# A change to a kernel

A Trainium2 kernel in Tile. Each change is traced through the code before it is run; then its result is given, and at the end why.

## The inputs

From the reference program:

~~~python
kernel_name = 'mk_conv_attn_hybrid_d4_conv_nchw256_880e36'
~~~

The reference program's inputs, by name, type and shape:

~~~text
x: float32 [2, 256, 48, 48]
L0_conv_ln_g: float32 [256]
L0_conv_ln_b: float32 [256]
L0_conv_pos_scale: float32 [1]
L0_conv_in_proj_w: float32 [1024, 256]
L0_conv_out_proj_w: float32 [256, 512]
L0_conv_conv_w_f: float32 [512, 4]
L0_conv_conv_b_f: float32 [512]
L0_conv_xproj_w_f: float32 [48, 512]
L0_conv_dtproj_w_f: float32 [512, 16]
L0_conv_dtproj_b_f: float32 [512]
L0_conv_A_log_f: float32 [512, 16]
L0_conv_D_f: float32 [512]
L0_conv_conv_w_b: float32 [512, 4]
L0_conv_conv_b_b: float32 [512]
L0_conv_xproj_w_b: float32 [48, 512]
L0_conv_dtproj_w_b: float32 [512, 16]
L0_conv_dtproj_b_b: float32 [512]
L0_conv_A_log_b: float32 [512, 16]
L0_conv_D_b: float32 [512]
L1_conv_Wqkv: float32 [256, 768]
L1_conv_bqkv: float32 [768]
L1_conv_dw_w: float32 [256, 1, 3, 3]
L1_conv_dw_b: float32 [256]
L1_conv_Wproj: float32 [256, 256]
L1_conv_bproj: float32 [256]
L1_conv_bn1_g: float32 [256]
L1_conv_bn1_b: float32 [256]
L1_conv_bn1_m: float32 [256]
L1_conv_bn1_v: float32 [256]
L1_conv_alpha1: float32 [1]
L1_conv_Wfc1: float32 [256, 2048]
L1_conv_bfc1: float32 [2048]
L1_conv_Wfc2: float32 [2048, 256]
L1_conv_bfc2: float32 [256]
L1_conv_bn2_g: float32 [256]
L1_conv_bn2_b: float32 [256]
L1_conv_bn2_m: float32 [256]
L1_conv_bn2_v: float32 [256]
L1_conv_alpha2: float32 [1]
L2_attn_W_embed: float32 [3, 768, 256]
L2_attn_b_embed: float32 [3, 768]
L2_attn_W_out: float32 [256, 768]
L2_attn_b_out: float32 [256]
L2_ffn_W_gat: float32 [256, 16]
L2_ffn_att_src: float32 [4, 4]
L2_ffn_att_dst: float32 [4, 4]
L2_ffn_b_gat: float32 [16]
L2_ffn_ln_gamma: float32 [16]
L2_ffn_ln_beta: float32 [16]
L2_ffn_W1: float32 [4, 256, 512]
L2_ffn_b1: float32 [4, 512]
L2_ffn_W2: float32 [4, 512, 256]
L2_ffn_b2: float32 [4, 256]
L2_ffn_edge_index: int32 [2, 1048576]
L3_attn_q_weight: float32 [256, 256]
L3_ffn_gate_w: float32 [256, 8]
L3_ffn_gate_b: float32 [8]
L3_ffn_w1: float32 [8, 256, 1024]
L3_ffn_b1: float32 [8, 1024]
L3_ffn_w2: float32 [8, 1024, 256]
L3_ffn_b2: float32 [8, 256]
~~~

## The kernel

This version passes the check below. Parts that the changes do not touch are left out, as marked.

~~~python
from contextlib import ExitStack
import numpy as np
import concourse.bass as bass
import concourse.tile as tile
from concourse import bass_isa, mybir
from concourse._compat import with_exitstack
from concourse.masks import make_identity
F32 = mybir.dt.float32
I32 = mybir.dt.int32
BF16 = mybir.dt.bfloat16
AF = mybir.ActivationFunctionType
ALU = mybir.AluOpType
AX = mybir.AxisListType
PSUM = bass.MemoryType.PSUM
DRAM = bass.MemoryType.DRAM
P = 128
NB, C, HH, WW = 2, 256, 48, 48
L = HH * WW
T = NB * L
NT = T // P
W = 384
NCH = L // W
# ... lines 23 to 36 left out
class Env:
    def __init__(self, ctx, tc, p):
        nc = self.nc = tc.nc
        self.tc, self.p, self.n_pools = tc, p, 0
        const = ctx.enter_context(tc.tile_pool(name="const", bufs=1))
        self.const = const
        self.dram = ctx.enter_context(tc.tile_pool(name="dram", bufs=1, space=DRAM))
        self.vec = const.tile([P, _NV], F32, name="vec")
        nc.sync.dma_start(self.vec, p["vecs"])
        self.ident = const.tile([P, P], F32, name="ident")
        make_identity(nc, self.ident)
# ... lines 48 to 54 left out
        self.xres = const.tile([P, 2, T], F32, name="xres")
# ... lines 56 to 58 left out
    def v(self, name, a=0, n=None):
        off, w = _VOFF[name]
        n = w - a if n is None else n
        return self.vec[:, off + a : off + a + n]
def bc(ap, shape, axis):
    return ap.unsqueeze(axis).to_broadcast(shape)
def layernorm(E, wp, ps, src, dst, eps, tag="ln"):
# ... lines 66 to 70 left out
    nc.vector.tensor_tensor(dst, src, bc(mp, [P, 2, w], 1), ALU.subtract)
# ... lines 72 to 77 left out
    nc.scalar.activation(rs, vp, AF.Sqrt, bias=E.eps[eps])
    nc.vector.reciprocal(rs, rs)
    nc.vector.tensor_tensor(dst, dst, bc(rs, [P, 2, w], 1), ALU.mult)
def load_x(E):
    xin = E.p["x"].rearrange("b (k p) n -> p b k n", p=P)
    for b in range(NB):
        for c in range(NCH):
            E.nc.sync.dma_start(
                E.xres[:, :, b * L + c * W : b * L + (c + 1) * W],
                xin[:, b, :, c * W : (c + 1) * W],
            )
@with_exitstack
def layer0(ctx, E):
# ... lines 91 to 104 stand in the diff
        w_dt[s] = big.tile([16, 512], F32, name=f"w_dt{s}")
        nc.sync.dma_start(w_dt[s], p[f"dtproj_wT_{s}"])
# ... lines 107 to 127 stand in the diff
    def project(b, c):
        cs = slice(c * W, (c + 1) * W)
        hc = up.tile([P, 2, W], F32, tag="h", name="h")
        layernorm(E, up, ps, E.xres[:, :, b * L + c * W : b * L + (c + 1) * W], hc, 1e-5, "mm")
        pos = up.tile([P, 2, W], F32, tag="pos", name="pos")
        nc.sync.dma_start(pos, p["pos"].rearrange("(k p) n -> p k n", p=P)[:, :, cs])
        for k in range(2):
            nc.scalar.activation(
                pos[:, k, :], pos[:, k, :], AF.Identity, bias=E.v("ln_b", k, 1), scale=E.v("pos_scale")
            )
            nc.vector.scalar_tensor_tensor(
# ... lines 139 to 145 stand in the diff
                for k in range(2):
# ... lines 147 to 160 stand in the diff
                w_cv[s][:, j, :], E.ident, E.v(f"conv_w_{s}", j, 1), None, ALU.mult
            )
    def before_scan(b, s, c):
        fwd = s == "f"
        t0 = c * W
        if (b, s) not in w_cv:
            taps(s)
            w_cv[b, s] = w_cv[s]
        xw = up.tile([P, DB, W + 3], F32, tag="xw", name="xw")
        nc.sync.dma_start(xw, xi_d[b][:, :, t0 + (0 if fwd else 3) : t0 + W + (3 if fwd else 6)])
        xs = wp.tile([P, DB, W], F32, tag="xs", name="xs", bufs=1)
        for d in range(DB):
            px = ps.tile([P, W], F32, tag="mm", name="px")
            for k in range(4):
                o = k if fwd else 3 - k
                nc.tensor.matmul(
                    px, lhsT=w_cv[s][:, d * 4 + k, :], rhs=xw[:, d, o : o + W],
                    start=k == 0, stop=k == 3,
# ... lines 179 to 184 stand in the diff
                pj, lhsT=w_x[s][:, d, :], rhs=xs[:, d, :], start=d == 0, stop=d == DB - 1
            )
        pr = wp.tile([48, W], F32, tag="pr", name="pr")
        nc.scalar.copy(pr, pj)
        bcd = dr.tile([48, W], F32, tag="bcd", name="bcd")
        nc.sync.dma_start(bcd[16:48, :], pr[16:48, :])
        dt = wp.tile([P, DB, W], F32, tag="dt", name="dt")
        ex = up.tile([P, DB, W], F32, tag="ex", name="ex")
        for d in range(DB):
            pd = ps.tile([P, W], F32, tag="mm", name="pd")
            nc.tensor.matmul(
                pd, lhsT=w_dt[s][:, d * P : (d + 1) * P], rhs=pr[0:16, :],
                start=True, stop=True,
            )
            nc.scalar.activation(ex[:, d, :], pd, AF.Abs, bias=E.v(f"dt_b_{s}", d, 1))
            nc.scalar.activation(dt[:, d, :], pd, AF.Relu, bias=E.v(f"dt_b_{s}", d, 1))
# ... lines 201 to 274 stand in the diff
                nc.tensor.matmul(
                    po, lhsT=w_out[:, d, m * P : (m + 1) * P], rhs=y[:, d, :],
                    start=d == 0, stop=d == DB - 1,
                )
            xr = E.xres[:, m, b * L + t0 : b * L + t0 + W]
            nc.vector.tensor_tensor(xr, xr, po, ALU.add)
    order = []
    for b in range(NB):
        order += [(b, "f", i, i) for i in range(NCH)] + [(b, "b", i, NCH - 1 - i) for i in range(NCH)]
    ahead = {i: (0, i + 2) for i in range(NCH - 2)} | {NCH + i: (1, i) for i in range(NCH)}
# ... lines 285 to 287 left out
    for i, (_, _, step, _) in enumerate(order):
# ... lines 289 to 294 left out
        scan(step, *now)
def same_block(E, wp, out, bits, value):
    nc = E.nc
    row = wp.tile([P, P], I32, tag="sb_row", name="sb_row")
    nc.gpsimd.iota(row, pattern=[[0, P]], base=0, channel_multiplier=1)
    nc.vector.tensor_single_scalar(row, row, bits, ALU.logical_shift_right)
    col = wp.tile([P, P], I32, tag="sb_col", name="sb_col")
    nc.gpsimd.iota(col, pattern=[[1, P]], base=0, channel_multiplier=0)
    nc.vector.tensor_single_scalar(col, col, bits, ALU.logical_shift_right)
    nc.vector.tensor_tensor(out, row, col, ALU.is_equal)
    nc.vector.tensor_scalar(out, out, value, None, ALU.mult)
@with_exitstack
def layer1(ctx, E):
    nc, tc, p = E.nc, E.tc, E.p
    HD, NTB = 32, L // P
    big = ctx.enter_context(tc.tile_pool(name="l1big", bufs=1))
    wp = ctx.enter_context(tc.tile_pool(name="l1w", bufs=2))
    wqkv = big.tile([P, 2, 768], F32, name="wqkv")
    nc.sync.dma_start(wqkv, p["Wqkv"].rearrange("(k p) m -> p k m", p=P))
    bkv = big.tile([P, 512], F32, name="bkv")
    nc.sync.dma_start(bkv, p["bqkv"][C:].partition_broadcast(P))
    wproj = big.tile([P, 2, C], F32, name="wproj")
    nc.sync.dma_start(wproj, p["Wproj"].rearrange("(k p) m -> p k m", p=P))
    wfc1 = big.tile([P, 2, 2048], F32, name="wfc1")
    nc.sync.dma_start(wfc1, p["Wfc1"].rearrange("(k p) m -> p k m", p=P))
    wfc2 = big.tile([P, 16, C], F32, name="wfc2")
    nc.sync.dma_start(wfc2, p["Wfc2"].rearrange("(k p) m -> p k m", p=P))
    gmat = big.tile([P, P], F32, name="gmat")
    same_block(E, wp, gmat, 3, 1.0 / 8)
    hmask = big.tile([P, P], F32, name="hmask")
    same_block(E, wp, hmask, 5, HD**-0.5)
    sc, of = {}, {}
    for j in "12":
        sc[j] = big.tile([P, 2], F32, name=f"sc{j}")
        of[j] = big.tile([P, 2], F32, name=f"of{j}")
        nc.scalar.activation(sc[j], E.v(f"bn{j}_v"), AF.Sqrt, bias=E.eps[1e-5])
# ... lines 331 to 333 left out
        nc.vector.tensor_tensor(of[j], E.v(f"bn{j}_b"), of[j], ALU.subtract)
        nc.vector.tensor_scalar(sc[j], sc[j], E.v(f"alpha{j}"), None, ALU.add)
    xn = big.tile([P, 2, L], F32, name="xn")
    q = big.tile([P, 2, L], F32, name="q")
    img = big.tile([P, 2, HH + 2, WW + 2], F32, name="img")
    nc.gpsimd.memset(img, 0.0)
    RW = W // WW
    for b in range(NB):
        xb = E.xres[:, :, b * L : (b + 1) * L]
        with (
            tc.tile_pool(name=f"l1ps{b}", bufs=2, space=PSUM) as ps,
            tc.tile_pool(name=f"l1ctx{b}", bufs=1, space=PSUM) as psc,
        ):
# ... lines 347 to 372 left out
                    pq = ps.tile([P, W], F32, tag="mm", name="pq")
# ... lines 374 to 383 left out
                pk = ps.tile([P, 512], F32, tag="mm", name="pk")
# ... lines 385 to 402 left out
                    pi = ps.tile([P, W], F32, tag="mm", name="pi")
# ... lines 404 to 410 left out
            for c in range(NCH):
# ... lines 412 to 428 left out
                    pp = ps.tile([P, W], F32, tag="mm", name="pp")
# ... lines 430 to 441 left out
                hid = wp.tile([P, 16, W], F32, tag="hid", name="hid")
                for f in range(16):
                    pf = ps.tile([P, W], F32, tag="mm", name="pf")
# ... lines 445 to 465 left out
def normalize_tokens(E, xn, eps=1e-5):
    tc = E.tc
    with (
        tc.tile_pool(name=f"lnw{E.uid()}", bufs=2) as wp,
        tc.tile_pool(name=f"lnp{E.uid()}", bufs=4, space=PSUM) as ps,
# ... lines 471 to 475 left out
def layer2_attn(ctx, E):
# ... lines 477 to 480 left out
    scale = C**-0.5
    big = ctx.enter_context(tc.tile_pool(name="l2big", bufs=1))
    xn = big.tile([P, 2, T], F32, name="xn")
    gm = big.tile([P, NH, 2, 2 * C], F32, name="gm")
    ub = big.tile([P, NH, 4], F32, name="ub")
    with (
        tc.tile_pool(name="l2wt", bufs=2) as wts,
        tc.tile_pool(name="l2wps", bufs=2, space=PSUM) as ps,
# ... lines 489 to 512 left out
    wp = ctx.enter_context(tc.tile_pool(name="l2w", bufs=2))
    ps = ctx.enter_context(tc.tile_pool(name="l2ps", bufs=3, space=PSUM))
    pss = ctx.enter_context(tc.tile_pool(name="l2pss", bufs=2, space=PSUM))
    for b in range(NB):
# ... lines 517 to 520 left out
            tp = ps.tile([P, C], F32, tag="mm", name="tp")
# ... lines 522 to 524 left out
        for h in range(NH):
# ... lines 526 to 529 left out
                    pq = ps.tile([P, HW2], F32, tag="mm", name="pq")
# ... lines 531 to 537 left out
            for t in range(ST):
# ... lines 539 to 551 left out
                nc.scalar.activation(
                    pr.rearrange("p (g w) -> p g w", g=2), sp[:, :, :HW2], AF.Exp,
                    bias=mx, scale=scale, accum_out=sm,
# ... lines 555 to 558 left out
                    tp = ps.tile([P, 3, P], F32, tag="mm", name="tp")
# ... lines 560 to 569 left out
                    po = ps.tile([P, HW2], F32, tag="mm", name="po")
# ... lines 571 to 576 left out
            for m in range(2):
                for g in range(2):
                    o = t0 + h * S + g * HW2
                    py = ps.tile([P, HW2], F32, tag="mm", name="py")
                    for k in range(2):
                        nc.tensor.matmul(
                            py, lhsT=gm[:, h, k, C + m * P : C + (m + 1) * P],
# ... lines 584 to 592 left out
class Edges:
    NL, SLOT, FIRST, NO = 16, 64, 16, 64
    FLAG = 0x10000000
    def __init__(self, ctx, E):
        nc, tc = E.nc, E.tc
        self.EP = EP = E.p["g_edge_index"].shape[1] // P
        keep = ctx.enter_context(tc.tile_pool(name="gkept", bufs=1))
        self.slots = keep.tile([P, self.NL, self.SLOT], F32, name="slots")
# ... lines 601 to 603 left out
        self.iota = keep.tile([P, P], I32, name="iota")
# ... lines 605 to 609 left out
    def sort(self, E, wp, ps):
        nc, tc, p = E.nc, E.tc, E.p
        NL, SLOT, FIRST, EP = self.NL, self.SLOT, self.FIRST, self.EP
        SB = EP // NL
        rest = wp.tile([P, self.NR], F32, tag="rest", name="rest", bufs=1)
        src, dst = (p["g_edge_index"][r].rearrange("(q f) -> q f", q=P) for r in range(2))
        nc.gpsimd.iota(self.iota, pattern=[[1, P]], base=0, channel_multiplier=0)
# ... lines 617 to 636 left out
        for r in range(SLOT // 8):
            for j in range(NL):
                part = rest[:, j * SB : (j + 1) * SB]
# ... lines 640 to 645 left out
        for out, a, b in ((some, 0, FIRST), (more, FIRST, SLOT)):
            part = self.slots[:, :, a:b]
# ... lines 648 to 666 left out
    def count_last(self, E, wp, ps):
# ... lines 668 to 670 left out
        GC = 32
# ... lines 672 to 674 left out
        for g in range(n // GC):
            gs = slice(g * GC, (g + 1) * GC)
            field = wp.tile([P, GC], I32, tag="field", name="field")
            lo = wp.tile([P, GC], F32, tag="lo", name="lo")
            hi = wp.tile([P, GC], F32, tag="hi", name="hi")
# ... lines 680 to 687 left out
            for j in range(GC):
                ol = wp.tile([P, P], BF16, tag="ol16", name="ol16", bufs=4)
# ... lines 690 to 695 left out
def target_maxima(E, edges, t_src, taken, best):
# ... lines 697 to 701 left out
    with (
        tc.tile_pool(name="gmax", bufs=1) as wp,
        tc.tile_pool(name="gmaxps", bufs=2, space=PSUM) as ps,
    ):
# ... lines 706 to 708 left out
        with tc.For_i(0, n_taken, 1):
# ... lines 710 to 712 left out
            ids = wp.tile([P, QW], F32, tag="ids", name="ids")
            ids_i = wp.tile([P, QW], I32, tag="ids_i", name="ids_i")
            for q in range(NT // QT):
# ... lines 716 to 718 left out
                with tc.For_i(0, EP, 1) as j:
# ... lines 720 to 727 left out
                    nc.gpsimd.indirect_dma_start(
                        out=gs, out_offset=None, in_=t_src[:, :],
                        in_offset=bass.IndirectOffsetOnAxis(ap=sidx, axis=0),
# ... lines 731 to 754 left out
def add_edges(E, pools, keys, t_src, t_dst, lo_row, hi_row, fp):
    nc = E.nc
    H, X, F, HI = 4, 4, 20, NT
    GQ = 8
# ... lines 759 to 764 left out
    part_i = ip.tile([P, n], I32, tag="part_i", name="part_i")
    lo = ip.tile([P, n], F32, tag="lo", name="lo")
    hi = ip.tile([P, n], F32, tag="hi", name="hi")
# ... lines 768 to 771 left out
    for q in range(n // GQ):
        gs = cp.tile([P, GQ, F], F32, tag="gs", name="gs")
        gd = cp.tile([P, GQ, 2 * H], F32, tag="gd", name="gd")
        for j in range(GQ):
            o = q * GQ + j
            nc.gpsimd.indirect_dma_start(
                out=gs[:, j, :], out_offset=None, in_=t_src[:, :],
                in_offset=bass.IndirectOffsetOnAxis(ap=sidx[:, o : o + 1], axis=0),
            )
            nc.gpsimd.indirect_dma_start(
                out=gd[:, j, :], out_offset=None, in_=t_dst[:, :],
                in_offset=bass.IndirectOffsetOnAxis(ap=didx[:, o : o + 1], axis=0),
# ... lines 784 to 789 left out
        rows = cp.tile([P, GQ, F], F32, tag="rows", name="rows", bufs=2)
# ... lines 791 to 799 left out
        for j in range(GQ):
            o = q * GQ + j
            ol = cp.tile([P, P], F32, tag="ol", name="ol", bufs=4)
# ... lines 803 to 813 left out
def graph_scores(E, xn, g, edges):
    nc, tc, p = E.nc, E.tc, E.p
    H, X, F, HI = 4, 4, 20, NT
    DUMMY = T
    with ExitStack() as ctx:
        keep = ctx.enter_context(tc.tile_pool(name="gkeep", bufs=1))
# ... lines 820 to 825 left out
        with (
            tc.tile_pool(name="gnode", bufs=1) as wp,
            tc.tile_pool(name="gnps", bufs=2, space=PSUM) as ps,
        ):
# ... lines 830 to 839 left out
            half = NT // 2
            for g2 in range(2):
                hp = ps.tile([P, half, H * X], F32, tag="hp", name="hp")
# ... lines 843 to 913 left out
        with (
            tc.tile_pool(name="goi", bufs=1) as ip,
            tc.tile_pool(name="goc", bufs=8) as cp,
            tc.tile_pool(name="gops", bufs=1, space=PSUM) as ps,
# ... lines 918 to 924 left out
        with (
            tc.tile_pool(name="gloop", bufs=1) as ip,
            tc.tile_pool(name="gcol", bufs=2) as cp,
            tc.tile_pool(name="gps", bufs=1, space=PSUM) as ps,
        ):
            with tc.For_i(0, n_rounds, 1):
# ... lines 931 to 933 left out
                for j in range(NP):
                    part = rest[:, j * 1024 : (j + 1) * 1024]
# ... lines 936 to 942 left out
        with tc.tile_pool(name="gsc", bufs=1) as wp:
# ... lines 944 to 993 left out
def layer2_ffn(ctx, E, edges):
    nc, tc, p = E.nc, E.tc, E.p
    NX, FT = 4, 4
    big = ctx.enter_context(tc.tile_pool(name="l2fbig", bufs=1))
    xn = big.tile([P, 2, T], F32, name="xn")
    w1 = big.tile([P, NX, 2, 512], F32, name="w1")
    w2 = big.tile([P, NX, FT, C], F32, name="w2")
# ... lines 1001 to 1003 left out
    b2 = big.tile([NX, C], F32, name="b2")
# ... lines 1005 to 1013 left out
    wp = ctx.enter_context(tc.tile_pool(name="l2fw", bufs=2))
    ps = ctx.enter_context(tc.tile_pool(name="l2fps", bufs=2, space=PSUM))
    pso = ctx.enter_context(tc.tile_pool(name="l2fpo", bufs=2, space=PSUM))
    for i in range(0, NT, 4):
        tp = ps.tile([NX, 512], F32, tag="mm", name="tp")
# ... lines 1019 to 1021 left out
    for c in range(T // W):
# ... lines 1023 to 1028 left out
        for e in range(NX):
            gp = ps.tile([P, W], F32, tag="gp", name="gp")
            nc.tensor.matmul(gp, lhsT=sel[:, e, :], rhs=gT[:, cs], start=True, stop=True)
            hid = wp.tile([P, FT, W], F32, tag="hid", name="hid")
            for f in range(FT):
                ph = ps.tile([P, W], F32, tag="mm", name="ph")
# ... lines 1035 to 1041 left out
            for m in range(2):
                for f in range(FT):
                    nc.tensor.matmul(
                        po[m], lhsT=w2[:, e, f, m * P : (m + 1) * P], rhs=hid[:, f, :],
                        start=False, stop=e == NX - 1 and f == FT - 1,
# ... lines 1047 to 1050 left out
def layer3_attn(ctx, E):
    nc, tc, p = E.nc, E.tc, E.p
    MT = L // P
    big = ctx.enter_context(tc.tile_pool(name="l3big", bufs=1))
    xn = big.tile([P, 2, T], F32, name="xn")
    wq = big.tile([P, 2, C], F32, name="wq")
    nc.sync.dma_start(wq, p["q_weight"].rearrange("(k p) m -> p k m", p=P))
    normalize_tokens(E, xn)
    qT = big.tile([P, 2, L], F32, name="qT")
    wp = ctx.enter_context(tc.tile_pool(name="l3w", bufs=3))
    tok = ctx.enter_context(tc.tile_pool(name="l3tok", bufs=2))
    ps = ctx.enter_context(tc.tile_pool(name="l3ps", bufs=4, space=PSUM))
    pso = ctx.enter_context(tc.tile_pool(name="l3po", bufs=2, space=PSUM))
    for b in range(NB):
        t0 = b * L
        xtok = tok.tile([P, MT, C], F32, tag="xtok", name="xtok")
        for i in range(MT):
            tp = ps.tile([P, C], F32, tag="mm", name="tp")
            for k in range(2):
                nc.tensor.transpose(
                    tp[:, k * P : (k + 1) * P], xn[:, k, t0 + i * P : t0 + (i + 1) * P], E.ident
                )
            nc.vector.tensor_copy(xtok[:, i, :], tp)
        for c in range(NCH):
            for m in range(2):
                pq = ps.tile([P, W], F32, tag="mm", name="pq")
                for k in range(2):
                    nc.tensor.matmul(
                        pq, lhsT=wq[:, k, m * P : (m + 1) * P],
                        rhs=xn[:, k, t0 + c * W : t0 + (c + 1) * W], start=k == 0, stop=k == 1,
                    )
                nc.scalar.copy(qT[:, m, c * W : (c + 1) * W], pq)
        for c in range(NCH):
            po = [pso.tile([P, W], F32, tag=f"po{m}", name=f"po{m}") for m in range(2)]
            for i in range(MT):
                sp = ps.tile([P, W], F32, tag="mm", name="sp")
                for k in range(2):
                    nc.tensor.matmul(
                        sp, lhsT=xn[:, k, t0 + i * P : t0 + (i + 1) * P],
# ... lines 1090 to 1093 left out
                for m in range(2):
                    nc.tensor.matmul(
                        po[m], lhsT=xtok[:, i, m * P : (m + 1) * P], rhs=at,
# ... lines 1097 to 1099 left out
                xr = E.xres[:, m, t0 + c * W : t0 + (c + 1) * W]
                nc.vector.tensor_tensor(xr, xr, po[m], ALU.add)
@with_exitstack
def layer3_ffn(ctx, E):
    nc, tc, p = E.nc, E.tc, E.p
    NX, FT, CAP = 8, 8, 720
# ... lines 1106 to 1120 stand in the diff
        w2 = wts.tile([P, FT, C], F32, tag="w2", name="w2")
        nc.sync.dma_start(w2, p["m_w2"][e].rearrange("(k p) m -> p k m", p=P))
        b2 = wts.tile([P, C], F32, tag="b2", name="b2")
        nc.sync.dma_start(b2, p["m_b2"][e].partition_broadcast(P))
        return w1, w2, b2
# ... lines 1126 to 1141 stand in the diff
        lp = ps.tile(full, F32, name="lp")
        for i in range(NT):
            for k in range(2):
                nc.tensor.matmul(
                    lp[:, i, :], lhsT=xn[:, k, i * P : (i + 1) * P], rhs=gw[:, k, :],
                    start=k == 0, stop=k == 1,
                )
        pb = wp.tile(full, F32, name="pb")
        nc.vector.tensor_tensor(pb, lp, bc(gb, full, 1), ALU.add)
        red = wp.tile([P, NT], F32, name="red")
        nc.vector.tensor_reduce(red, pb, AX.X, ALU.max)
        nc.vector.tensor_tensor(pb, pb, bc(red, full, 2), ALU.subtract)
        nc.scalar.activation(pb, pb, AF.Exp)
# ... lines 1155 to 1165 stand in the diff
        )
        idx = wp.tile([P, NT], F32, name="idx")
# ... lines 1168 to 1181 stand in the diff
        nc.tensor.matmul(tp, lhsT=ones, rhs=oh, start=True, stop=True)
        tot = wp.tile(full, F32, name="tot")
        nc.vector.tensor_copy(tot, tp)
        run = wp.tile(full, F32, name="run")
        for e in range(NX):
            nc.vector.tensor_tensor_scan(
                run[:, :, e], ones[:, :NT], tot[:, :, e], 0.0, ALU.mult, ALU.add
            )
        nc.vector.tensor_tensor(run, run, tot, ALU.subtract)
        nc.vector.tensor_tensor(run, run, pp, ALU.add)
        nc.vector.tensor_tensor(run, run, oh, ALU.mult)
# ... lines 1193 to 1220 stand in the diff
        tc.tile_pool(name="l3xps", bufs=2, space=PSUM) as ps,
    ):
        for e in range(NX):
# ... lines 1224 to 1232 stand in the diff
                    tp = ps.tile([P, HC], F32, tag="tp", name="tp")
                    for j in range(JT // 2):
                        nc.tensor.transpose(
                            tp[:, j * JP : (j + 1) * JP],
                            xe[:, g * (JT // 2) + j, k * P : (k + 1) * P], E.ident[:JP, :JP],
                        )
                    nc.vector.tensor_copy(xT[:, k, g * HC : (g + 1) * HC], tp)
            hid = wp.tile([P, FT, CAP], F32, tag="hid", name="hid")
            for f in range(FT):
                for g in range(2):
                    gs = slice(g * HC, (g + 1) * HC)
                    ph = ps.tile([P, HC], F32, tag="ph", name="ph")
                    for k in range(2):
                        nc.tensor.matmul(
                            ph, lhsT=w1[:, k, f * P : (f + 1) * P], rhs=xT[:, k, gs],
                            start=k == 0, stop=k == 1,
                        )
# ... lines 1250 to 1291 stand in the diff
    out = E.p["out"].rearrange("b (k p) n -> p b k n", p=P)
    for b in range(NB):
        for c in range(NCH):
            E.nc.sync.dma_start(
                out[:, b, :, c * W : (c + 1) * W],
                E.xres[:, :, b * L + c * W : b * L + (c + 1) * W],
            )
@with_exitstack
def hybrid_kernel(ctx: ExitStack, tc: tile.TileContext, p: dict):
    E = Env(ctx, tc, p)
# ... lines 1302 to 1304 left out
    with ExitStack() as kept:
        edges = Edges(kept, E)
        with (
            tc.tile_pool(name="gedge", bufs=2) as wp,
            tc.tile_pool(name="gedps", bufs=1, space=PSUM) as ps,
# ... lines 1310 to 1317 left out
def _pos_table():
# ... lines 1319 to 1322 left out
    return np.concatenate([np.sin(s), np.cos(s)], axis=0).astype(f)
def lay_out(i):
# ... lines 1325 to 1328 left out
    def one(a):
        return np.broadcast_to(np.asarray(a).reshape(1, 1), (P, 1))
    l0, l1 = "L0_conv_", "L1_conv_"
    v = {
        "pos_scale": one(i[l0 + "pos_scale"]), "ln_g": cols(i[l0 + "ln_g"]), "ln_b": cols(i[l0 + "ln_b"]),
        "bq": cols(np.asarray(i[l1 + "bqkv"])[:C]), "dw_w": cols(np.asarray(i[l1 + "dw_w"]).reshape(C, 9)),
        "alpha1": one(i[l1 + "alpha1"]), "alpha2": one(i[l1 + "alpha2"]),
# ... lines 1336 to 1343 left out
    a = {"vecs": np.concatenate([v[n] for n, _ in _VEC], axis=1)}
    a["x"] = np.asarray(i["x"]).reshape(NB, C, L)
    a["pos"] = _pos_table()
    a["in_proj_wT"] = np.asarray(i[l0 + "in_proj_w"]).T
    a["out_proj_wT"] = np.asarray(i[l0 + "out_proj_w"]).T
    for s in "fb":
        a[f"xproj_wT_{s}"] = np.asarray(i[f"{l0}xproj_w_{s}"]).T
        a[f"dtproj_wT_{s}"] = np.asarray(i[f"{l0}dtproj_w_{s}"]).T
# ... lines 1352 to 1375 left out
~~~

## The check

Each version is built for the chip and then run in the instruction-level simulator with its race detector on. The run must end, and the outputs must be finite and agree with the reference within bounds. A version can fail by a data race, a semaphore race, a deadlock, NaN or inf, wrong values, a read of memory that it has not written, or a refusal by the build. The simulator fills memory that was never written with NaN and refuses most reads of bytes that still belong to an earlier tile. Tile gives a tile its slot at its first write; tiles of one tag take their slots in the order in which the code first writes them, while other ready work may be reordered; a deadlock over slots is found when the kernel is built. The race detector takes semaphore waits and drains, with what follows from them, as order. Queue order serves between TensorE's matmuls and transposes, except in the row-tile case below; on another engine it does not order a compute instruction's write after an earlier compute instruction's read, whatever the distance. It also counts as data races, when nothing orders them, two engines on one PSUM bank and 32-partition quadrant, reads included; two matmuls from different row tiles of one tiling mode into one bank and quadrant; and two Pool instructions in which different Q7 cores both read or both write the same 16 partitions, the cores being counted from each operand's start partition. A wait on an engine's compute instruction covers its earlier compute instructions. Most reads of SBUF or PSUM bytes last written under another tensor's name are refused, padding included.

## Change 1, to the kernel above

~~~diff
--- before.py
+++ after.py
@@ -91,14 +91,13 @@
     nc, tc, p = E.nc, E.tc, E.p
     NS, DB = 16, 4
     GN = 4
-    GP = (1, 3)
     big = ctx.enter_context(tc.tile_pool(name="l0big", bufs=1))
     dr = ctx.enter_context(tc.tile_pool(name="l0d", bufs=2, space=DRAM))
     w_in = big.tile([P, 2, 1024], F32, name="w_in")
     nc.sync.dma_start(w_in, p["in_proj_wT"].rearrange("(k p) m -> p k m", p=P))
     w_out = big.tile([P, DB, C], F32, name="w_out")
     nc.sync.dma_start(w_out, p["out_proj_wT"].rearrange("(k p) m -> p k m", p=P))
-    w_x, w_dt, nega, w_d = {}, {}, {}, {}
+    w_x, w_dt, nega = {}, {}, {}
     for s in "fb":
         w_x[s] = big.tile([P, DB, 48], F32, name=f"w_x{s}")
         nc.sync.dma_start(w_x[s], p[f"xproj_wT_{s}"].rearrange("(k p) m -> p k m", p=P))
@@ -107,21 +106,22 @@
         nega[s] = big.tile([P, DB * NS], F32, name=f"nega{s}")
         nc.scalar.activation(nega[s], E.v(f"A_log_{s}"), AF.Exp)
         nc.vector.tensor_scalar(nega[s], nega[s], -1.0, None, ALU.mult)
-        w_d[s] = big.tile([P, DB, P], F32, name=f"w_d{s}")
-        for d in range(DB):
-            nc.vector.tensor_scalar(w_d[s][:, d, :], E.ident, E.v(f"D_{s}", d, 1), None, ALU.mult)
     state = big.tile([P, DB, NS], F32, name="state")
     wp = ctx.enter_context(tc.tile_pool(name="l0w", bufs=2))
     up = ctx.enter_context(tc.tile_pool(name="l0u", bufs=1))
-    psh = ctx.enter_context(tc.tile_pool(name="l0ps_h", bufs=3, space=PSUM))
+    psh = ctx.enter_context(tc.tile_pool(name="l0ps_h", bufs=1, space=PSUM))
     ps = ctx.enter_context(tc.tile_pool(name="l0ps_s", bufs=1, space=PSUM))
     psy = ctx.enter_context(tc.tile_pool(name="l0ps_y", bufs=1, space=PSUM))
-    xi_d, sz_d, yf_d = [], [], []
+    NPAIR = 3
+    pairs = psh.tile([P, NPAIR, 2, W], F32, name="pairs")
+    xi_d, z_d, yf_d = [], [], []
+    one = up.tile([P, 1], F32, name="one")
+    nc.vector.memset(one, 1.0)
     edge = up.tile([P, DB, 3], F32, name="edge")
     nc.vector.memset(edge, 0.0)
     for b in range(NB):
         xi_d.append(E.dram.tile([P, DB, L + 6], F32, name=f"xi_d{b}"))
-        sz_d.append(E.dram.tile([P, NCH, DB, W], F32, name=f"sz_d{b}"))
+        z_d.append(E.dram.tile([P, NCH, DB, W], F32, name=f"z_d{b}"))
         yf_d.append(E.dram.tile([P, NCH, DB, W], F32, name=f"yf_d{b}"))
         nc.sync.dma_start(xi_d[b][:, :, 0:3], edge)
         nc.sync.dma_start(xi_d[b][:, :, L + 3 : L + 6], edge)
@@ -139,7 +139,6 @@
                 hc[:, k, :], hc[:, k, :], E.v("ln_g", k, 1), pos[:, k, :], ALU.mult, ALU.add
             )
         for half in range(2):
-            out = up.tile([P, DB, W], F32, tag="xz", name="xz")
             for m in range(DB):
                 px = ps.tile([P, W], F32, tag="mm", name="px")
                 o = (half * DB + m) * P
@@ -147,14 +146,17 @@
                     nc.tensor.matmul(
                         px, lhsT=w_in[:, k, o : o + P], rhs=hc[:, k, :], start=k == 0, stop=k == 1
                     )
-                nc.scalar.copy(out[:, m, :], px)
-            if half:
-                nc.scalar.activation(out, out, AF.Silu)
-                nc.sync.dma_start(sz_d[b][:, c], out)
-            else:
-                nc.sync.dma_start(xi_d[b][:, :, 3 + c * W : 3 + (c + 1) * W], out)
-    w_cv = {}
+                out = wp.tile([P, W], F32, tag="xz", name="xz")
+                nc.scalar.copy(out, px)
+                if half:
+                    nc.sync.dma_start(z_d[b][:, c, m], out)
+                else:
+                    nc.sync.dma_start(xi_d[b][:, m, 3 + c * W : 3 + (c + 1) * W], out)
+    w_cv, w_d = {}, {}
     def taps(s):
+        w_d[s] = up.tile([P, DB, P], F32, tag="w_d", name="w_d")
+        for d in range(DB):
+            nc.vector.tensor_scalar(w_d[s][:, d, :], E.ident, E.v(f"D_{s}", d, 1), None, ALU.mult)
         w_cv[s] = up.tile([P, DB * 4, P], F32, tag="w_cv", name="w_cv")
         for j in range(DB * 4):
             nc.vector.tensor_scalar(
@@ -179,6 +181,11 @@
                 )
             nc.scalar.activation(xs[:, d, :], px, AF.Identity, bias=E.v(f"conv_b_{s}", d, 1))
         nc.scalar.activation(xs, xs, AF.Silu)
+        sz = None
+        if not fwd:
+            sz = up.tile([P, DB, W], F32, tag="sz", name="sz")
+            nc.sync.dma_start(sz, z_d[b][:, c])
+            nc.scalar.activation(sz, sz, AF.Silu)
         pj = ps.tile([48, W], F32, tag="mm", name="pj")
         for d in range(DB):
             nc.tensor.matmul(
@@ -201,74 +208,76 @@
         nc.scalar.activation(ex, ex, AF.Exp, scale=-1.0)
         dtu = wp.tile([P, DB, W], F32, tag="dtu", name="dtu")
         ln = up.tile([P, DB, W], F32, tag="y", name="ln")
-        nc.vector.tensor_scalar(dtu, ex, 1.0, None, ALU.add)
+        nc.scalar.activation(dtu, ex, AF.Identity, bias=one)
         nc.scalar.activation(ln, dtu, AF.Ln)
-        nc.vector.tensor_scalar(dtu, dtu, -1.0, None, ALU.add)
-        nc.vector.tensor_tensor(ex, ex, dtu, ALU.subtract)
+        nc.vector.scalar_tensor_tensor(ex, dtu, -1.0, ex, ALU.add, ALU.subtract)
         nc.vector.tensor_tensor(dt, dt, ln, ALU.add)
-        nc.vector.tensor_tensor(dt, dt, ex, ALU.add)
+        nc.vector.tensor_tensor(dt, dt, ex, ALU.subtract)
         nc.gpsimd.tensor_tensor(dtu, dt, xs, ALU.mult)
-        return b, s, c, xs, dt, dtu, bcd
-    def scan(step, b, s, c, xs, dt, dtu, bcd):
+        return b, s, c, xs, dt, dtu, bcd, sz
+    used = 0
+    def scan(step, b, s, c, xs, dt, dtu, bcd, sz):
+        nonlocal used
         fwd = s == "f"
         t0 = c * W
-        yp = [psy.tile([P, W], F32, tag=f"y{d}", name=f"yp{d}") for d in range(DB)]
+        edge = W - 1 if fwd else 0
+        y = up.tile([P, DB, W], F32, tag="y", name="y")
         if not fwd:
             yf = up.tile([P, DB, W], F32, tag="yf", name="yf")
             nc.sync.dma_start(yf, yf_d[b][:, c])
-            sz = up.tile([P, DB, W], F32, tag="sz", name="sz")
-            nc.sync.dma_start(sz, sz_d[b][:, c])
-        for d in range(DB):
-            nc.tensor.matmul(
-                yp[d], lhsT=w_d[s][:, d, :], rhs=xs[:, d, :], start=True, stop=False
-            )
-        for g in range(NS // GN):
-            bb = wp.tile([P, GN, W], F32, tag="bb", name="bb")
-            nc.sync.dma_start(bb, bcd[16 + g * GN : 16 + (g + 1) * GN, :].partition_broadcast(P))
-            cc = wp.tile([P, GN, W], F32, tag="cc", name="cc")
-            nc.sync.dma_start(cc, bcd[32 + g * GN : 32 + (g + 1) * GN, :].partition_broadcast(P))
-            for d in range(DB):
-                db = wp.tile([P, GN, W], F32, tag="db", name="db")
-                nc.gpsimd.tensor_tensor(
-                    db, bc(dtu[:, d, :], [P, GN, W], 1), bb, ALU.mult
+        def states(d, n, to, db):
+            nonlocal used
+            da = pairs[:, used % NPAIR]
+            used += 1
+            to = da if to is None else to
+            for j in range(2):
+                nc.scalar.activation(
+                    da[:, j], dt[:, d, :], AF.Exp,
+                    scale=nega[s][:, d * NS + n + j : d * NS + n + j + 1],
                 )
-                for j in range(GN):
-                    n = g * GN + j
-                    on_pool = j in GP
-                    hs = psh.tile([P, W], F32, tag="hs", name="hs")
-                    nc.scalar.activation(
-                        hs, dt[:, d, :], AF.Exp,
-                        scale=nega[s][:, d * NS + n : d * NS + n + 1],
-                    )
-                    to = wp.tile([P, W], F32, tag="ho", name="ho") if on_pool else hs
-                    init = 0.0 if step == 0 else state[:, d, n : n + 1]
-                    if fwd:
-                        nc.vector.tensor_tensor_scan(to, hs, db[:, j], init, ALU.mult, ALU.add)
-                        last = to[:, W - 1 : W]
-                    else:
-                        nc.vector.tensor_tensor_scan(
-                            to[:, ::-1], hs[:, ::-1], db[:, j, ::-1], init, ALU.mult, ALU.add
+                init = 0.0 if step == 0 else state[:, d, n + j : n + j + 1]
+                if fwd:
+                    nc.vector.tensor_tensor_scan(to[:, j], da[:, j], db[:, j], init, ALU.mult, ALU.add)
+                else:
+                    nc.vector.tensor_tensor_scan(
+                        to[:, j, ::-1], da[:, j, ::-1], db[:, j, ::-1], init, ALU.mult, ALU.add
+                    )
+            if step < NCH - 1:
+                nc.scalar.copy(state[:, d, n : n + 2], to[:, :, edge])
+            return to
+        for half in range(2):
+            ds = range(half * 2, half * 2 + 2)
+            yp = {d: psy.tile([P, W], F32, tag=f"y{d % 2}", name=f"yp{d % 2}") for d in ds}
+            for g in range(NS // GN):
+                bb = wp.tile([P, GN, W], F32, tag="bb", name="bb")
+                nc.sync.dma_start(bb, bcd[16 + g * GN : 16 + (g + 1) * GN, :].partition_broadcast(P))
+                cc = wp.tile([P, GN, W], F32, tag="cc", name="cc")
+                nc.sync.dma_start(cc, bcd[32 + g * GN : 32 + (g + 1) * GN, :].partition_broadcast(P))
+                for d in ds:
+                    db = wp.tile([P, GN, W], F32, tag="db", name="db")
+                    nc.gpsimd.tensor_tensor(db, bc(dtu[:, d, :], [P, GN, W], 1), bb, ALU.mult)
+                    n = g * GN
+                    ho = wp.tile([P, 2, W], F32, tag="ho", name="ho")
+                    states(d, n, ho, db[:, 0:2])
+                    hp = wp.tile([P, 2, W], F32, tag="hp", name="hp")
+                    nc.gpsimd.tensor_tensor(hp, ho, cc[:, 0:2], ALU.mult)
+                    hs = states(d, n + 2, None, db[:, 2:4])
+                    hv = wp.tile([P, 2, W], F32, tag="hv", name="hv")
+                    nc.vector.tensor_tensor(hv, hs, cc[:, 2:4], ALU.mult)
+                    for j, h in enumerate((hv[:, 0], hv[:, 1], hp[:, 0], hp[:, 1])):
+                        nc.tensor.matmul(
+                            yp[d], lhsT=E.ident, rhs=h, start=g == 0 and j == 0, stop=False
                         )
-                        last = to[:, 0:1]
-                    if step < NCH - 1:
-                        nc.scalar.copy(state[:, d, n : n + 1], last)
-                    hc = wp.tile([P, W], F32, tag="hc", name="hc", bufs=4)
-                    (nc.gpsimd if on_pool else nc.vector).tensor_tensor(
-                        hc, to, cc[:, j, :], ALU.mult
-                    )
-                    nc.tensor.matmul(
-                        yp[d], lhsT=E.ident, rhs=hc, start=False, stop=fwd and n == NS - 1
-                    )
-        y = up.tile([P, DB, W], F32, tag="y", name="y")
+            for d in ds:
+                nc.tensor.matmul(yp[d], lhsT=w_d[s][:, d, :], rhs=xs[:, d, :], start=False, stop=fwd)
+                if fwd:
+                    nc.scalar.copy(y[:, d, :], yp[d])
+                else:
+                    nc.tensor.matmul(yp[d], lhsT=E.ident, rhs=yf[:, d, :], start=False, stop=True)
+                    nc.vector.tensor_tensor(y[:, d, :], yp[d], sz[:, d, :], ALU.mult)
         if fwd:
-            for d in range(DB):
-                nc.scalar.copy(y[:, d, :], yp[d])
             nc.sync.dma_start(yf_d[b][:, c], y)
             return
-        for d in range(DB):
-            nc.tensor.matmul(yp[d], lhsT=E.ident, rhs=yf[:, d, :], start=False, stop=True)
-        for d in range(DB):
-            nc.vector.tensor_tensor(y[:, d, :], yp[d], sz[:, d, :], ALU.mult)
         for m in range(2):
             po = ps.tile([P, W], F32, tag="mm", name="po")
             for d in range(DB):
@@ -1106,15 +1115,22 @@
     JT = 6
     JP = CAP // JT
     HC = CAP // 2
+    NJ = NX * JT
     FMAX = 3.4028234663852886e38
     keep = ctx.enter_context(tc.tile_pool(name="l3keep", bufs=1))
     wts = ctx.enter_context(tc.tile_pool(name="l3wt", bufs=2))
-    buf = E.dram.tile([NX * CAP, C], F32, name="buf")
-    ybuf = E.dram.tile([NX * CAP, C], F32, name="ybuf")
+    xt_d = E.dram.tile([T, C], F32, name="xt_d")
+    ybuf = E.dram.tile([NX * CAP + 1, C], F32, name="ybuf")
     full = [P, NT, NX]
-    share = keep.tile([P, NT], F32, name="share")
-    put = keep.tile([P, NT], I32, name="put")
     get = keep.tile([P, NT], I32, name="get")
+    token = keep.tile([JP, NJ], I32, name="token")
+    share_s = keep.tile([JP, NJ], F32, name="share_s")
+    limit = keep.tile([P, 2, C], F32, name="limit")
+    nc.vector.memset(limit[:, 0, :], 1e4)
+    nc.vector.memset(limit[:, 1, :], -1e4)
+    zero = keep.tile([1, C], F32, name="zero")
+    nc.vector.memset(zero, 0.0)
+    nc.sync.dma_start(ybuf[NX * CAP : NX * CAP + 1, :], zero)
     def weights(e):
         w1 = wts.tile([P, 2, FT * P], F32, tag="w1", name="w1")
         nc.sync.dma_start(w1, p["m_w1"][e].rearrange("(k p) m -> p k m", p=P))
@@ -1126,16 +1142,28 @@
     ready = weights(0)
     with ExitStack() as gate:
         wp = gate.enter_context(tc.tile_pool(name="l3gate", bufs=1))
-        zero = wp.tile([P, 9, C], F32, name="zero")
-        nc.gpsimd.memset(zero, 0.0)
-        for z in range(5):
-            rows = NX * CAP // 5
-            nc.sync.dma_start(buf[z * rows : (z + 1) * rows, :].rearrange("(q r) d -> q r d", q=P), zero)
+        tk = gate.enter_context(tc.tile_pool(name="l3tok", bufs=3))
         gw = wp.tile([P, 2, NX], F32, name="gw")
         nc.sync.dma_start(gw, p["m_gate_w"].rearrange("(k p) e -> p k e", p=P))
         gb = wp.tile([P, NX], F32, name="gb")
         nc.sync.dma_start(gb, p["m_gate_b"].partition_broadcast(P))
         xn = wp.tile([P, 2, T], F32, name="xn")
+        ids_i = wp.tile([P, P], I32, name="ids_i")
+        nc.gpsimd.iota(ids_i, pattern=[[1, P]], base=0, channel_multiplier=0)
+        ids = wp.tile([P, P], F32, name="ids")
+        nc.vector.tensor_copy(ids, ids_i)
+        part_i = wp.tile([P, 1], I32, name="part_i")
+        nc.gpsimd.iota(part_i, pattern=[[0, 1]], base=0, channel_multiplier=1)
+        part = wp.tile([P, 1], F32, name="part")
+        nc.vector.tensor_copy(part, part_i)
+        upto = wp.tile([P, P], F32, name="upto")
+        nc.vector.tensor_scalar(upto, ids, part, None, ALU.is_ge)
+        ones = wp.tile([P, P], F32, name="ones")
+        nc.vector.memset(ones, 1.0)
+        tid_i = wp.tile([P, NT], I32, name="tid_i")
+        nc.gpsimd.iota(tid_i, pattern=[[P, NT]], base=1, channel_multiplier=1)
+        tid = wp.tile([P, NT], F32, name="tid")
+        nc.vector.tensor_copy(tid, tid_i)
         normalize_tokens(E, xn)
         ps = gate.enter_context(tc.tile_pool(name="l3gps", bufs=1, space=PSUM))
         pst = gate.enter_context(tc.tile_pool(name="l3tps", bufs=4, space=PSUM))
@@ -1155,11 +1183,8 @@
         nc.vector.tensor_reduce(red, pb, AX.X, ALU.add)
         nc.vector.reciprocal(red, red)
         nc.vector.tensor_tensor(pb, pb, bc(red, full, 2), ALU.mult)
+        share = wp.tile([P, NT], F32, name="share")
         nc.vector.tensor_reduce(share, pb, AX.X, ALU.max)
-        ids_i = wp.tile([P, P], I32, name="ids_i")
-        nc.gpsimd.iota(ids_i, pattern=[[1, P]], base=0, channel_multiplier=0)
-        ids = wp.tile([P, P], F32, name="ids")
-        nc.vector.tensor_copy(ids, ids_i)
         nc.vector.tensor_tensor(pb, pb, bc(share, full, 2), ALU.is_lt)
         nc.vector.scalar_tensor_tensor(
             pb, pb, float(NX), bc(ids[:, :NX], full, 1), ALU.mult, ALU.add
@@ -1168,14 +1193,6 @@
         nc.vector.tensor_reduce(idx, pb, AX.X, ALU.min)
         oh = wp.tile(full, F32, name="oh")
         nc.vector.tensor_tensor(oh, bc(ids[:, :NX], full, 1), bc(idx, full, 2), ALU.is_equal)
-        part_i = wp.tile([P, 1], I32, name="part_i")
-        nc.gpsimd.iota(part_i, pattern=[[0, 1]], base=0, channel_multiplier=1)
-        part = wp.tile([P, 1], F32, name="part")
-        nc.vector.tensor_copy(part, part_i)
-        upto = wp.tile([P, P], F32, name="upto")
-        nc.vector.tensor_scalar(upto, ids, part, None, ALU.is_ge)
-        ones = wp.tile([P, P], F32, name="ones")
-        nc.vector.memset(ones, 1.0)
         pp = ps.tile(full, F32, name="pp")
         nc.tensor.matmul(pp, lhsT=upto, rhs=oh, start=True, stop=True)
         tp = ps.tile(full, F32, name="tp")
@@ -1193,28 +1210,46 @@
         pos = wp.tile([P, NT], F32, name="pos")
         nc.vector.tensor_reduce(pos, run, AX.X, ALU.add)
         nc.vector.tensor_scalar(pos, pos, -1.0, None, ALU.add)
+        hi = wp.tile([P, NT], F32, name="hi")
+        nc.vector.tensor_scalar(hi, pos, float(JP), None, ALU.is_ge)
+        for k in range(2, JT):
+            nc.vector.scalar_tensor_tensor(hi, pos, float(k * JP), hi, ALU.is_ge, ALU.add)
+        lo = wp.tile([P, NT], F32, name="lo")
+        nc.vector.scalar_tensor_tensor(lo, hi, float(-JP), pos, ALU.mult, ALU.add)
+        nc.vector.scalar_tensor_tensor(hi, idx, float(JT), hi, ALU.mult, ALU.add)
         over = wp.tile([P, NT], F32, name="over")
-        nc.vector.tensor_scalar(over, pos, float(CAP), None, ALU.is_ge)
-        kept = wp.tile([P, NT], F32, name="kept")
-        nc.vector.tensor_scalar(kept, pos, float(CAP), None, ALU.is_lt)
-        nc.vector.tensor_tensor(share, share, kept, ALU.mult)
-        nc.vector.tensor_scalar(pos, pos, float(CAP - 1), None, ALU.min)
+        nc.vector.tensor_scalar(over, pos, float(CAP), float(NX * CAP), ALU.is_ge, ALU.mult)
+        nc.vector.tensor_tensor(hi, hi, over, ALU.add)
+        rhs = wp.tile([P, NT, 2, NJ], F32, name="rhs")
+        table = [P, NT, NJ]
+        nc.vector.tensor_tensor(
+            rhs[:, :, 0, :], bc(ids[:, :NJ], table, 1), bc(hi, table, 2), ALU.is_equal
+        )
+        nc.vector.tensor_tensor(rhs[:, :, 1, :], rhs[:, :, 0, :], bc(share, table, 2), ALU.mult)
+        nc.vector.tensor_tensor(rhs[:, :, 0, :], rhs[:, :, 0, :], bc(tid, table, 2), ALU.mult)
+        tb = ps.tile([JP, 2, NJ], F32, name="tb")
+        for i in range(NT):
+            ol = tk.tile([P, JP], F32, tag="ol", name="ol")
+            nc.vector.tensor_scalar(ol, ids[:, :JP], lo[:, i : i + 1], None, ALU.is_equal)
+            nc.tensor.matmul(
+                tb, lhsT=ol, rhs=rhs[:, i], start=i == 0, stop=i == NT - 1
+            )
+        nc.vector.tensor_scalar(token, tb[:, 0, :], -1.0, 0.0, ALU.add, ALU.max)
+        nc.vector.tensor_copy(share_s, tb[:, 1, :])
         nc.vector.scalar_tensor_tensor(pos, idx, float(CAP), pos, ALU.mult, ALU.add)
-        nc.vector.tensor_copy(get, pos)
-        nc.vector.scalar_tensor_tensor(pos, over, float(NX * CAP), pos, ALU.mult, ALU.add)
-        nc.vector.tensor_copy(put, pos)
-        xtok = wp.tile([P, NT, C], F32, name="xtok")
-        for i in range(NT):
-            xp = pst.tile([P, C], F32, tag="xp", name="xp")
-            for k in range(2):
-                nc.tensor.transpose(
-                    xp[:, k * P : (k + 1) * P], xn[:, k, i * P : (i + 1) * P], E.ident
-                )
-            nc.scalar.copy(xtok[:, i, :], xp)
-        for i in range(NT):
-            nc.gpsimd.indirect_dma_start(
-                out=buf[:, :], out_offset=bass.IndirectOffsetOnAxis(ap=put[:, i : i + 1], axis=0),
-                in_=xtok[:, i, :], in_offset=None, bounds_check=NX * CAP - 1, oob_is_err=False,
+        nc.vector.tensor_tensor(pos, pos, over, ALU.add)
+        nc.vector.tensor_scalar(get, pos, float(NX * CAP), None, ALU.min)
+        TG = 3
+        for g in range(0, NT, TG):
+            xtok = tk.tile([P, TG, C], F32, tag="xtok", name="xtok")
+            for i in range(TG):
+                o = (g + i) * P
+                xp = pst.tile([P, C], F32, tag="xp", name="xp")
+                for k in range(2):
+                    nc.tensor.transpose(xp[:, k * P : (k + 1) * P], xn[:, k, o : o + P], E.ident)
+                nc.scalar.copy(xtok[:, i, :], xp)
+            nc.sync.dma_start(
+                xt_d[g * P : (g + TG) * P, :].rearrange("(i p) d -> p i d", p=P), xtok
             )
     with (
         tc.tile_pool(name="l3x", bufs=2) as wp,
@@ -1224,9 +1259,13 @@
             w1, w2, b2 = ready
             if e + 1 < NX:
                 ready = weights(e + 1)
-            rows = slice(e * CAP, (e + 1) * CAP)
             xe = wp.tile([JP, JT, C], F32, tag="xe", name="xe")
-            nc.sync.dma_start(xe, buf[rows, :].rearrange("(j p) d -> p j d", p=JP))
+            for j in range(JT):
+                o = e * JT + j
+                nc.gpsimd.indirect_dma_start(
+                    out=xe[:, j, :], out_offset=None, in_=xt_d[:, :],
+                    in_offset=bass.IndirectOffsetOnAxis(ap=token[:, o : o + 1], axis=0),
+                )
             xT = wp.tile([P, 2, CAP], F32, tag="xT", name="xT")
             for k in range(2):
                 for g in range(2):
@@ -1250,42 +1289,49 @@
                     nc.scalar.activation(
                         hid[:, f, gs], ph, AF.Relu, bias=E.v("m_b1", e * FT + f, 1)
                     )
-            ye = wp.tile([JP, JT, C], F32, tag="ye", name="ye")
-            for j in range(JT):
-                py = ps.tile([JP, C], F32, tag="py", name="py")
-                for f in range(FT):
-                    nc.tensor.matmul(
-                        py, lhsT=hid[:, f, j * JP : (j + 1) * JP], rhs=w2[:, f, :],
-                        start=f == 0, stop=f == FT - 1,
-                    )
-                nc.vector.tensor_tensor(ye[:, j, :], py, b2[:JP, :], ALU.add)
-            nc.sync.dma_start(ybuf[rows, :].rearrange("(j p) d -> p j d", p=JP), ye)
+            JG = 2
+            for j0 in range(0, JT, JG):
+                ye = wp.tile([JP, JG, C], F32, tag="ye", name="ye")
+                for j in range(JG):
+                    py = ps.tile([JP, C], F32, tag="py", name="py")
+                    for f in range(FT):
+                        o = (j0 + j) * JP
+                        nc.tensor.matmul(
+                            py, lhsT=hid[:, f, o : o + JP], rhs=w2[:, f, :],
+                            start=f == 0, stop=f == FT - 1,
+                        )
+                    nc.vector.tensor_tensor(ye[:, j, :], py, b2[:JP, :], ALU.add)
+                    o = e * JT + j0 + j
+                    nc.vector.tensor_scalar(
+                        ye[:, j, :], ye[:, j, :], share_s[:, o : o + 1], None, ALU.mult
+                    )
+                fin = wp.tile([JP, JG, C], F32, tag="fin", name="fin")
+                nc.gpsimd.memset(fin, 0.0)
+                is_num = wp.tile([JP, JG, C], I32, tag="is_num", name="is_num")
+                nc.vector.tensor_tensor(is_num, ye, ye, ALU.is_equal)
+                nc.vector.copy_predicated(fin, is_num, ye)
+                for s, op in enumerate((ALU.is_gt, ALU.is_lt)):
+                    inf = wp.tile([JP, JG, C], I32, tag="inf", name="inf")
+                    nc.vector.tensor_scalar(inf, ye, -FMAX if s else FMAX, None, op)
+                    for j in range(JG):
+                        nc.vector.copy_predicated(fin[:, j, :], inf[:, j, :], limit[:JP, s, :])
+                o = e * CAP + j0 * JP
+                nc.sync.dma_start(
+                    ybuf[o : o + JG * JP, :].rearrange("(j p) d -> p j d", p=JP), fin
+                )
     with (
-        tc.tile_pool(name="l3y", bufs=3) as wp,
+        tc.tile_pool(name="l3y", bufs=6) as wp,
         tc.tile_pool(name="l3yps", bufs=4, space=PSUM) as ps,
     ):
-        limit = keep.tile([P, 2, C], F32, name="limit")
-        nc.vector.memset(limit[:, 0, :], 1e4)
-        nc.vector.memset(limit[:, 1, :], -1e4)
         for i in range(NT):
             yt = wp.tile([P, C], F32, tag="yt", name="yt")
             nc.gpsimd.indirect_dma_start(
                 out=yt, out_offset=None, in_=ybuf[:, :],
                 in_offset=bass.IndirectOffsetOnAxis(ap=get[:, i : i + 1], axis=0),
             )
-            nc.vector.tensor_scalar(yt, yt, share[:, i : i + 1], None, ALU.mult)
-            fin = wp.tile([P, C], F32, tag="fin", name="fin")
-            nc.vector.memset(fin, 0.0)
-            is_num = wp.tile([P, C], I32, tag="is_num", name="is_num")
-            nc.vector.tensor_tensor(is_num, yt, yt, ALU.is_equal)
-            nc.vector.copy_predicated(fin, is_num, yt)
-            for s, op in enumerate((ALU.is_gt, ALU.is_lt)):
-                inf = wp.tile([P, C], I32, tag="inf", name="inf")
-                nc.vector.tensor_scalar(inf, yt, -FMAX if s else FMAX, None, op)
-                nc.vector.copy_predicated(fin, inf, limit[:, s, :])
             yp = ps.tile([P, 2, P], F32, tag="yp", name="yp")
             for k in range(2):
-                nc.tensor.transpose(yp[:, k, :], fin[:, k * P : (k + 1) * P], E.ident)
+                nc.tensor.transpose(yp[:, k, :], yt[:, k * P : (k + 1) * P], E.ident)
             xr = E.xres[:, :, i * P : (i + 1) * P]
             nc.vector.tensor_tensor(xr, xr, yp, ALU.add)
 def store_out(E):
~~~

### Trace

1. The hunks in order, no judgement.
 - layer0 setup: `GP` goes. `w_d` leaves pool `big`. `psh` goes from bufs=3 to bufs=1 and holds one tile `pairs` [P,3,2,384]. `one` is added, and `sz_d` becomes `z_d`.
 - project: `out` becomes [P,W] in `wp`, tag "xz". `z_d` stores the half before Silu.
 - taps: `w_d[s]` is built in `up`, tag "w_d".
 - before_scan: `sz` is loaded and put through Silu here, in `up`, tag "sz". The softplus arithmetic is regrouped.
 - The `psy` tags become y0 and y1, the `w_d` matmul moves to the end of each half, and `y` is written at the end of each half. Pool and Vector work on pairs.
 - layer3 gate: the scatter into `buf` is replaced by a slot table `tb` [120,2,48], `token`, `share_s` and `xt_d`. `ybuf` gains a zero row 5760.
 - layer3 experts: rows are gathered through `token`, and the clean-up of non-finite values moves before the `ybuf` store.
 - layer3 tail: gather, transpose and the add into `xr` only.

2. PSUM in layer0. `pairs` takes 3·2·384·4 = 9216 bytes, which is 4.5 banks, padded to 5. `psy` now takes two tags, 2 banks. Before, `psh` took 3 and `psy` 4, which left `ps` one bank. The new sum is 5+1+2 = 8, so it fits.

3. Do the slots of `pairs` collide? Slot 0 covers bytes 0–3071, slot 1 covers 3072–6143 and slot 2 covers 6144–9215. Slots 0 and 1 therefore share bank 1. ScalarE may write slot 1 while VectorE scans slot 0. Both are accesses to one tensor, and Tile serializes any same-bank pair of two engines within a tensor. Each scan has one PSUM tensor input, `da`, beside `db` in SBUF. `hv` has one PSUM input, `hs`. Pool multiplies `ho`, which is SBUF, by `cc`. This closes against the PSUM page of the Trainium skill: GpSimd has no PSUM operand, and no Vector instruction has two PSUM tensor inputs.

4. Accumulation in `yp`. For d=0, g=0, j=0 `start` is true. Sixteen identity matmuls follow over four g, then `w_d`, then for backward `yf` with stop=True. The tiles y0 and y1 are in separate banks, so the two open groups do not clear each other.

5. Arithmetic of softplus. `dtu` = 1+ex, then ex becomes (dtu−1)−ex, and dt = dt+ln−ex. The old form added ex−(dtu−1), so the value is the same. `one` is set by memset before its use as a bias.

6. The order of calls. Lines 285–287 and 289–294 are left out. The printed loop is `for i, (_, _, step, _) in enumerate(order):` and its last statement is `scan(step, *now)`. The loop discards b, s and c of the current item, and `now` carries them from an earlier `before_scan`. Since `scan` ends the body, the `before_scan` of item i+1 stands before `scan` of item i. The `bufs=1` on `xs` beside double-buffered `dt`, `dtu` and `pr` fits that reading, as does `ahead`, which for batch 0 projects chunk i+2 at i. This is inferred, not printed.

7. `sz` with bufs=1. sz(i+1) waits for the multiplies of scan(i). Nothing in before_scan(i+1) other than its own Silu needs sz(i+1), so this alone costs time but forms no cycle.

8. `xs` with bufs=1 (`xs = wp.tile([P, DB, W], F32, tag="xs", name="xs", bufs=1)`). Its readers used to be the projections, `dtu`, and the `w_d` matmuls that opened `scan`. All four `yp` had their own banks then, so those matmuls needed nothing from later in the scan. Now `nc.tensor.matmul(yp[d], lhsT=w_d[s][:, d, :], rhs=xs[:, d, :], start=False, stop=fwd)` closes each half. The last read of xs(i) is d=3 in half 1.

9. `psy` with bufs=1. In half 1, yp[2] takes tag y0, whose only slot holds yp[0]. For forward, yp[0] is released after `nc.scalar.copy(y[:, d, :], yp[d])` at the end of half 0. That copy is the first write to y(i). So half 1 cannot begin accumulating until y(i) has a slot.

10. Tag "y" in `up`, bufs=1. `ln = up.tile([P, DB, W], F32, tag="y", name="ln")` in before_scan shares it with `y` in scan. By step 6 ln(i+1) is first written before y(i) in code order, and tiles of one tag keep that order. Hence y(i) waits for ln(i+1) to be written, read by `dt` and released.

11. Can ln(1) be written while scan(0) is in half 0? ln(1) reads `dtu`, which reads `ex`, which comes from `pd`, from `pr`, from `pj`, whose rhs is xs(1). xs(1) needs the slot of xs(0). By step 8 that is released only after the d=2 and d=3 `w_d` matmuls of scan(0). By step 9 those need the copy into y(0). By step 10 y(0) needs ln(1). The chain returns to its start:
 y(0) → ln(1) → xs(1) → release of xs(0) → yp[2] → release of yp[0] → y(0).

12. Does reordering of ready work break this? Each link is a data dependency, a slot release or the order within a tag, so no member becomes ready. i=0 is the first scan and is already forward. In the old code y(0) was written after all matmuls, and xs(0) was freed at the opening `w_d` matmuls, so ln(1) could finish first. The halves together with the late xs read create the cycle.

13. layer3 counts. NJ = 8·6 = 48 and JP = 120. `tb` has 96 floats, within one bank. Gate PSUM: lp, pp, tp and tb take four banks and `pst` takes four, 8 in all. For an overflow, hi gains 5760 and matches no column, and `get` is clamped to 5760, the zeroed row. Empty slots give token max(−1,0)=0 and share 0. All rows of `xt_d` are written, since 12 groups of 3·128 make 4608. These close.

14. layer0's SBUF grows by about 4 KiB: ho, hp and hv add 9216 bytes, xz gives back 3072 and `w_d` 2048. The total cannot be formed from the printed lines.

15. Weighing. The only fault found is the slot cycle of step 11. It needs the look-ahead inferred in step 6 and then holds on every schedule from the first scan. The forecast is that the build reports a deadlock over slots while scheduling layer0; the remaining doubt is the unprinted loop body.

Verdict before the run: it deadlocks (chance of passing: 10 in 100).

### Result

The version deadlocked.

~~~text
DeadlockException: Deadlock detected!
Tile w_d_2864 (needed by I-2865, InstTensorScalarPtr from kernel.py::159) is waiting for a slot of tag 'w_d' (without tag= or offset=, a tile's tag is its name) of pool 'l0u' (bufs=1); all of that tag's slots are held by w_d_208.
Tile w_cv_2869 (needed by I-2870, InstTensorScalarPtr from kernel.py::162) is waiting for a slot of tag 'w_cv' (without tag= or offset=, a tile's tag is its name) of pool 'l0u' (bufs=1); all of that tag's slots are held by w_cv_213.
Tile pos_1404 (needed by I-1405, InstDMACopy from kernel.py::133) is waiting for a slot of tag 'pos' (without tag= or offset=, a tile's tag is its name) of pool 'l0u' (bufs=1); all of that tag's slots are held by pos_890.
Tile xw_944 (needed by I-945, InstDMACopy from kernel.py::172) is waiting for a slot of tag 'xw' (without tag= or offset=, a tile's tag is its name) of pool 'l0u' (bufs=1); all of that tag's slots are held by xw_430.
Tile px_439 (needed by I-440, InstMatmult from kernel.py::178) is waiting for a slot of tag 'mm' of pool 'l0ps_s' (bufs=1); all of that tag's slots are held by px_433.
Tile xs_432 (needed by I-438, InstActivation from kernel.py::182) is waiting for a slot of tag 'xs' (without tag= or offset=, a tile's tag is its name) of pool 'l0w' (bufs=1); all of that tag's slots are held by xs_232.
Tile yp0_685 (needed by I-708, InstMatmult from kernel.py::268) is waiting for a slot of tag 'y0' of pool 'l0ps_y' (bufs=1); all of that tag's slots are held by yp0_495.
Tile yp1_686 (needed by I-729, InstMatmult from kernel.py::268) is waiting for a slot of tag 'y1' of pool 'l0ps_y' (bufs=1); all of that tag's slots are held by yp1_496.
Tile hp_745 (needed by I-746, InstTensorTensor from kernel.py::263) is waiting for a slot of tag 'hp' (without tag= or offset=, a tile's tag is its name) of pool 'l0w' (bufs=2); all of that tag's slots are held by hp_699, hp_720.
[cut]
~~~

## Trying a fix

Step 11 found this cycle: xs_432 waits on xs_232; yp0_685 and yp1_686 wait on yp0_495 and yp1_496, and px_439 and hp_745 queue behind them. The printed part of the message has no line for tag "y". A repair must take ln off that tag; dtu can hold the logarithm without new space.

~~~diff
--- before.py
+++ after.py
@@ -208,9 +208,8 @@
         nc.scalar.activation(ex, ex, AF.Exp, scale=-1.0)
         dtu = wp.tile([P, DB, W], F32, tag="dtu", name="dtu")
-        ln = up.tile([P, DB, W], F32, tag="y", name="ln")
         nc.scalar.activation(dtu, ex, AF.Identity, bias=one)
-        nc.scalar.activation(ln, dtu, AF.Ln)
         nc.vector.scalar_tensor_tensor(ex, dtu, -1.0, ex, ALU.add, ALU.subtract)
-        nc.vector.tensor_tensor(dt, dt, ln, ALU.add)
+        nc.scalar.activation(dtu, dtu, AF.Ln)
+        nc.vector.tensor_tensor(dt, dt, dtu, ALU.add)
         nc.vector.tensor_tensor(dt, dt, ex, ALU.subtract)
         nc.gpsimd.tensor_tensor(dtu, dt, xs, ALU.mult)
~~~

With ln gone, y(i) waits only for y(i-1), so half 0 drains, half 1 starts and xs is released. The correction reads dtu before Ln overwrites it, so the values stay the same, and no tile or byte is added. In backward scans po waits behind the next pd, which needs only the scan's earlier matmuls, so no cycle returns. Unprinted loop lines and layer3, not yet simulated, carry the remaining risk. Chance of passing: 82 in 100.

The patched version passed the check.

The run confirms the cycle: with `ln` off tag "y" the build finishes and layer3 passes too, though the patched version was not run on a chip. The patch cures the fault and keeps the change. `Ln` can no longer overlap the subtraction that reads `dtu`. "A repair must take ln off that tag" is too strong: by the printed code, dropping `bufs=1` from `xs` breaks the cycle as well, for 6144 more bytes per partition.

## Why change 1 failed

The deciding rule is from the check's statement: a tile takes its slot at its first write, and tiles of one tag are first written in code order. A tag with one slot, shared by two stages of a pipelined loop, therefore ties the earlier chunk's write to the later chunk's.

Before the change, four separate `yp` tags and `w_d` matmuls at the start of `scan` let `xs` go early, and forward `y` was written only after all matmuls.

On a chip. The build stops while the instructions are being ordered, so no program exists and nothing reaches a chip.

The trace in hindsight. The forecast was right, and by the real cause. Step 11 decided it, built on steps 8, 9 and 10. The message confirms the xs and y0 links; the link of step 10 is not in the printed part, but the patched version, which takes away that link alone, passes.

In step 4 the sixteen identity matmuls include the one with `start` true, so fifteen follow it.

Recounted: 5+1+2 banks, 9216 bytes for `pairs`, a net 4096 bytes in step 14 before `one` and padding (`ho`, `hp` and `hv` add 15360, and its 9216 is what is left after the 6144 of the dropped `hc`, which the step does not name), 12·384 = 4608 rows.

Step 6 rested on left-out lines: the order of `before_scan` and `scan` was inferred. The message bears it out, since xs_432 is numbered before yp0_495. The bank count for `ps` in step 2 is borne out by the patched version, which keeps these pools and builds. No second fault was named, and the run of the patched version showed none.

To carry over. When a change moves the last read of a tile whose tag has few slots later in a software-pipelined loop, follow the next chunk's tiles through shared tags and reused PSUM slots, in code order of first writes, to see whether that read now waits on the next chunk.
